# A change to a kernel

A Trainium2 kernel in Tile. Each change is traced through the code before it is run; then its result is given, and at the end why.

## The reference

~~~python
import numpy as np
import jax
import jax.numpy as jnp
def _softmax(x, axis=-1):
    return jax.nn.softmax(x, axis=axis)
def _gelu(x):
    return jax.nn.gelu(x, approximate=True)
def _silu(x):
    return jax.nn.silu(x)
def _sigmoid(x):
    return jax.nn.sigmoid(x)
def _layernorm(x, axis=-1, eps=1e-05):
    m = jnp.mean(x, axis=axis, keepdims=True)
    v = jnp.var(x, axis=axis, keepdims=True)
    return (x - m) / jnp.sqrt(v + eps)
def _scatter_add(tgt, idx, src, axis=0):
    return tgt.at[idx].add(src)
def _segment_sum(src, seg, n):
    return jax.ops.segment_sum(src, seg, n)
kernel_name = 'mk_adaln_d1_jaxref_r4_f00bca'
def setup_inputs(seed: int=0):
    np.random.seed(seed)
    _w = jnp.asarray
    def _L0_attn_setup():
        import jax, jax.numpy as jnp
        import numpy as np
        EPS = 1e-08
        def _combine(c1, c2):
            a1, b1 = c1
            a2, b2 = c2
            return (a1 * a2, a2 * b1 + b2)
        key = jax.random.key(seed)
        ks = jax.random.split(key, 5)
        B, S, D = (4, 512, 256)
        H = 2 * D
        x = jax.random.normal(ks[0], (B, S, D), dtype=jnp.float32)
        rms_scale = jnp.ones((D,), dtype=jnp.float32)
        split_scale = jax.random.uniform(ks[1], (D,), dtype=jnp.float32)
        W_K = jax.random.normal(ks[2], (D, H), dtype=jnp.float32) * D ** (-0.5)
        W_ugg = jax.random.normal(ks[3], (D, 3 * H), dtype=jnp.float32) * D ** (-0.5)
        W_out = jax.random.normal(ks[4], (H, D), dtype=jnp.float32) * H ** (-0.5)
        return {'x': x, 'rms_scale': rms_scale, 'split_scale': split_scale, 'W_K': W_K, 'W_ugg': W_ugg, 'W_out': W_out}
    _L0_attn_in = _L0_attn_setup()
    def _L0_ffn_setup():
        import jax, jax.numpy as jnp
        import numpy as np
        N_EMBED = 256
        FFN_HIDDEN = 1024
        NUM_EXPERTS = 8
        TOP_K = 2
        key = jax.random.key(seed)
        ks = jax.random.split(key, 8)
        d, f, E = (N_EMBED, FFN_HIDDEN, NUM_EXPERTS)
        s_d = 1.0 / np.sqrt(d)
        s_f = 1.0 / np.sqrt(f)
        return {'x': jax.random.normal(ks[0], (2, 512, d), dtype=jnp.float32), 'Wg': jax.random.uniform(ks[1], (d, E), jnp.float32, -s_d, s_d), 'bg': jax.random.uniform(ks[2], (E,), jnp.float32, -s_d, s_d), 'W1': jax.random.uniform(ks[3], (E, d, f), jnp.float32, -s_d, s_d), 'b1': jax.random.uniform(ks[4], (E, f), jnp.float32, -s_d, s_d), 'W2': jax.random.uniform(ks[5], (E, f, d), jnp.float32, -s_f, s_f), 'b2': jax.random.uniform(ks[6], (E, d), jnp.float32, -s_f, s_f)}
    _L0_ffn_in = _L0_ffn_setup()
    _L0_c = _w((lambda *s: np.random.randn(*s).astype(np.float32) * 0.05)(4, 256))
    _L0_wmod = _w((lambda *s: np.random.randn(*s).astype(np.float32) * 0.05)(256, 6 * 256) * 256 ** (-0.5))
    _d = {'L0_attn_x': _L0_attn_in['x'], 'L0_attn_rms_scale': _L0_attn_in['rms_scale'], 'L0_attn_split_scale': _L0_attn_in['split_scale'], 'L0_attn_W_K': _L0_attn_in['W_K'], 'L0_attn_W_ugg': _L0_attn_in['W_ugg'], 'L0_attn_W_out': _L0_attn_in['W_out'], 'L0_ffn_Wg': _L0_ffn_in['Wg'], 'L0_ffn_bg': _L0_ffn_in['bg'], 'L0_ffn_W1': _L0_ffn_in['W1'], 'L0_ffn_b1': _L0_ffn_in['b1'], 'L0_ffn_W2': _L0_ffn_in['W2'], 'L0_ffn_b2': _L0_ffn_in['b2'], 'L0_c': _L0_c, 'L0_wmod': _L0_wmod}
    _x0 = _d['L0_attn_x']
    _d['L0_attn_x'] = jax.random.normal(jax.random.fold_in(jax.random.key(seed), 1), (4, 1024, 256), dtype=_x0.dtype)
    del _x0
    return _d
def reference(L0_attn_x, L0_attn_rms_scale, L0_attn_split_scale, L0_attn_W_K, L0_attn_W_ugg, L0_attn_W_out, L0_ffn_Wg, L0_ffn_bg, L0_ffn_W1, L0_ffn_b1, L0_ffn_W2, L0_ffn_b2, L0_c, L0_wmod):
    def _L0_attn_ref(x, rms_scale, split_scale, W_K, W_ugg, W_out):
        import jax, jax.numpy as jnp
        import numpy as np
        EPS = 1e-08
        def _combine(c1, c2):
            a1, b1 = c1
            a2, b2 = c2
            return (a1 * a2, a2 * b1 + b2)
        B, S, D = x.shape
        residual = x
        norm = jnp.linalg.norm(x, axis=-1, keepdims=True) * D ** (-0.5)
        xn = rms_scale * x / (norm + EPS) * split_scale
        K = jax.nn.sigmoid(xn @ W_K)
        u, g_in, g_out = jnp.split(xn @ W_ugg, 3, axis=-1)
        u = u * jax.nn.sigmoid(g_in) * (1.0 - K)
        g_out = jax.nn.sigmoid(g_out)
        Kshift = jnp.concatenate([jnp.zeros_like(K[:, :1]), K[:, :-1]], axis=1)
        _, outputs = jax.lax.associative_scan(_combine, (Kshift, u), axis=1)
        y = outputs * g_out @ W_out
        return y + residual
    def _L0_ffn_ref(x, Wg, bg, W1, b1, W2, b2):
        import jax, jax.numpy as jnp
        import numpy as np
        N_EMBED = 256
        FFN_HIDDEN = 1024
        NUM_EXPERTS = 8
        TOP_K = 2
        gate_scores = jax.nn.softmax(x @ Wg + bg, axis=-1)
        topk_scores, topk_idx = jax.lax.top_k(gate_scores, TOP_K)
        topk_scores = topk_scores / (jnp.sum(topk_scores, axis=-1, keepdims=True) + 1e-08)
        onehot = jax.nn.one_hot(topk_idx, NUM_EXPERTS, dtype=x.dtype)
        combine_w = jnp.einsum('bsk,bske->bse', topk_scores, onehot)
        output = jnp.zeros_like(x)
        for e in range(NUM_EXPERTS):
            h = jax.nn.gelu(x @ W1[e] + b1[e])
            y = h @ W2[e] + b2[e]
            output = output + y * combine_w[..., e:e + 1]
        return output
    x = L0_attn_x
    mod = (_silu(L0_c) @ L0_wmod).reshape(L0_c.shape[0], 6, 1, -1)
    sa, ca, ga, sb, cb, gb = (mod[:, 0], mod[:, 1], mod[:, 2], mod[:, 3], mod[:, 4], mod[:, 5])
    ga = (2 * (ga >= 0) - 1) * jnp.maximum(jnp.abs(ga), 0.25)
    gb = (2 * (gb >= 0) - 1) * jnp.maximum(jnp.abs(gb), 0.25)
    h = _layernorm(x, axis=-1) * (1 + ca) + sa
    x = x + ga * _L0_attn_ref(h, L0_attn_rms_scale, L0_attn_split_scale, L0_attn_W_K, L0_attn_W_ugg, L0_attn_W_out)
    h = _layernorm(x, axis=-1) * (1 + cb) + sb
    x = x + gb * _L0_ffn_ref(h, L0_ffn_Wg, L0_ffn_bg, L0_ffn_W1, L0_ffn_b1, L0_ffn_W2, L0_ffn_b2)
    return x
_drawn_inputs = setup_inputs
def setup_inputs(seed=0):
    import zlib
    import numpy as np
    out = dict(_drawn_inputs(seed))
    spreads = {'L0_attn_rms_scale': (1.0, 0.6)}
    factors = {'L0_attn_split_scale': 4.433,
     'L0_attn_W_K': 8.0,
     'L0_ffn_bg': 8.0,
     'L0_ffn_b1': 25.42,
     'L0_ffn_b2': 8.0}
    for name, (base, spread) in spreads.items():
        noise = np.random.default_rng([zlib.crc32(name.encode()), seed]).standard_normal(out[name].shape)
        drawn = base * np.exp(spread * noise) if base else spread * noise
        out[name] = jnp.asarray(drawn.astype(out[name].dtype))
    for name, factor in factors.items():
        out[name] = (out[name] * factor).astype(out[name].dtype)
    return out
~~~

## The kernel

This version passes the check below. Parts that the changes do not touch are left out, as marked.

~~~python
from contextlib import ExitStack
import concourse.bass as bass
import concourse.tile as tile
from concourse import mybir
from concourse.bass import IndirectOffsetOnAxis, ds, ts
from concourse.masks import make_identity
from concourse._compat import with_exitstack
F32 = mybir.dt.float32
I32 = mybir.dt.int32
AF = mybir.ActivationFunctionType
ALU = mybir.AluOpType
AX = mybir.AxisListType
PSUM = bass.MemoryType.PSUM
# ... lines 14 to 33 left out
):
    nc = tc.nc
    P = 128
    B, S, D = x.shape
    H = W_out.shape[0]
    E, _, F = W1.shape
    T = B * S
    KC = D // P
    HC = H // P
    FC = F // P
    NT = S // P
    TB = 512
    NB = S // TB
    NCH = T // TB
    TPB = TB // P
    TK = 256
    HK = TK // P
    LN_EPS = 1e-5
    RMS_EPS = 1e-8
    TOPK_EPS = 1e-8
# ... lines 54 to 60 stand in the diff
    hx = dram.tile([T, 2 * D], F32, tag="hx", name="hx")
    n_places = E * T + TK
    lists = dram.tile([n_places, 2], I32, tag="lists", name="lists")
    rows = dram.tile([B, 6, D], F32, tag="rows", name="rows")
    b1d = dram.tile([E, P, FC], F32, tag="b1d", name="b1d")
    out_rows = out.rearrange("b s d -> (b s) d")
    const = ctx.enter_context(tc.tile_pool(name="const", bufs=1))
    apool = ctx.enter_context(tc.tile_pool(name="attn", bufs=1))
    deep = ctx.enter_context(tc.tile_pool(name="deep", bufs=2))
    work = ctx.enter_context(tc.tile_pool(name="work", bufs=3))
# ... lines 71 to 78 stand in the diff
            engines={
                mybir.EngineType.PE, mybir.EngineType.DVE,
                mybir.EngineType.Activation, mybir.EngineType.SP,
            }
        )
    )
# ... lines 85 to 93 stand in the diff
        X[c_] = {"x": xb}
    setup_ctx = ctx.enter_context(ExitStack())
    setup = setup_ctx.enter_context(tc.tile_pool(name="setup", bufs=1))
    c_sb = setup.tile([B, D], F32, tag="c", name="c_sb")
    wmod_sb = setup.tile([P, KC, 6 * D], F32, tag="wmod", name="wmod_sb")
    b1_sb = setup.tile([E * FC, P], F32, tag="b1", name="b1_sb")
    rms_sb = setup.tile([P, KC], F32, tag="rms", name="rms_sb")
    split_sb = setup.tile([P, KC], F32, tag="split", name="split_sb")
    rs_sb = const.tile([P, KC], F32, tag="rs", name="rs_sb")
    wg_sb = const.tile([P, KC, E], F32, tag="wg", name="wg_sb")
    bg_sb = const.tile([P, E], F32, tag="bg", name="bg_sb")
    wmod_r = wmod.rearrange("(k p) m -> p k m", p=P)
    wu_r = W_ugg.rearrange("(k p) h -> p k h", p=P)
# ... lines 107 to 124 stand in the diff
    nc.gpsimd.memset(ones, 1.0)
    before = const.tile([P, P], F32, tag="before", name="before")
    nc.gpsimd.affine_select(
        before, ones, [[1, P]], ALU.is_gt, 0.0, base=0, channel_multiplier=-1
    )
    rank_of = const.tile([P, NT, E], F32, tag="rank_of", name="rank_of")
    head = const.tile([P, E], F32, tag="head", name="head")
# ... lines 132 to 134 left out
    again = const.tile([P, E, NT], F32, tag="again", name="again")
    nc.gpsimd.memset(again, 1.0)
    nc.gpsimd.memset(again[:, :, 0:1], 0.0)
    count = const.tile([P, E], F32, tag="count", name="count")
    nc.gpsimd.memset(count, 0.0)
    token = const.tile([P, NT], F32, tag="token", name="token")
    nc.gpsimd.iota(
        token, [[P, NT]], base=0, channel_multiplier=1, allow_small_or_imprecise_dtypes=True
    )
    number = const.tile([P, NJ], F32, tag="number", name="number")
# ... lines 145 to 152 stand in the diff
    nc.gpsimd.iota(pre[:, :, 0], [[1, n_pre]], base=0, channel_multiplier=n_pre % P)
    expo = const.tile([P, 2, TPB], F32, tag="expo", name="expo")
    nc.gpsimd.memset(expo[:, 0, :], -0.5)
    nc.gpsimd.memset(expo[:, 1, :], 0.5)
    def clamp_gate(g, what: str):
        shape = [g.shape[0], D]
        size = setup.tile(shape, F32, tag="size", name=f"size{what}")
        sign = setup.tile(shape, F32, tag="sign", name=f"sign{what}")
        nc.vector.tensor_scalar(size, g, -1.0, 0.25, ALU.mult, ALU.max)
        nc.vector.tensor_max(size, size, g)
        nc.vector.tensor_scalar(sign, g, 0.0, 2.0, ALU.is_ge, ALU.mult)
# ... lines 164 to 180 stand in the diff
    scT = setup.tile([P, KC, B], F32, tag="scT", name="scT")
    pt = ps_tr.tile([P, TB], F32, tag="tr", name="pt_c")
    for k in range(KC):
        nc.tensor.transpose(pt[:, k * B : (k + 1) * B], sc[:, ts(k, P)], ident[:B, :B])
# ... lines 185 to 194 stand in the diff
        for k in range(KC):
            nc.tensor.matmul(
                pm[:, :w],
                lhsT=scB[:, k, :],
                rhs=wmod_sb[:, k, ds(i * TB, w)],
                start=(k == 0),
                stop=(k == KC - 1),
# ... lines 202 to 236 stand in the diff
        nc.vector.tensor_copy(b1T.rearrange("p e c -> p (e c)"), pb[:, : E * FC])
# ... lines 238 to 248 stand in the diff
            nc.scalar.dma_start(
# ... lines 250 to 291 stand in the diff
            for t in range(TPB):
                nc.tensor.transpose(pt[:, ts(t, P)], src[:, t, ts(k, P)], ident)
            if scales:
                nc.scalar.activation(dst[:, k, :], pt, AF.Copy, scale=rs_sb[:, k : k + 1])
            else:
                nc.scalar.copy(dst[:, k, :], pt)
    def a_turn(c_):
# ... lines 299 to 313 stand in the diff
                    ps,
                    lhsT=w[:, k, col : col + P],
                    rhs=hT[:, k, :],
# ... lines 317 to 353 stand in the diff
            X[c_]["py"].append(py)
            for t in range(2):
# ... lines 356 to 377 stand in the diff
            )
# ... lines 379 to 397 stand in the diff
        hT = deep.tile([P, KC, TB], F32, tag="hT2", name=f"hT2_{c_}", bufs=1)
        X[c_]["hT2"] = hT
        transposes(X[c_]["h2"], hT, f"f{c_}", False)
    sh = [P, NT, E]
    def wide(v):
        return v.unsqueeze(2).broadcast_to((P, NT, E))
    def over(v):
        return v.unsqueeze(1).broadcast_to((P, NT, E))
    R = {}
    def f_gate(c_):
        b, i = divmod(c_, NB)
        if i == 0:
            R[b] = {"p": small.tile(sh, F32, tag="p", name=f"p_{b}")}
        hT = X[c_]["hT2"]
        pl = ps_tr.tile([P, TPB, E], F32, tag="tr", name=f"pl_{c_}")
        for n in range(TPB):
            for k in range(KC):
                nc.tensor.matmul(
                    pl[:, n, :],
                    lhsT=hT[:, k, ts(n, P)],
                    rhs=wg_sb[:, k, :],
                    start=(k == 0),
                    stop=(k == KC - 1),
                )
        nc.vector.tensor_add(
# ... lines 423 to 429 stand in the diff
            in_=what,
            in_offset=None,
            bounds_check=E * T - 1,
            oob_is_err=False,
        )
        for other in scattered[kind]:
            tc.declare_no_dep(ins.ins, other.ins, reason="other places")
        if kind == "in" and not scattered[kind]:
            wait_for(ins, scattered["out"])
        scattered[kind].append(ins)
    def r_softmax(b):
        p = R[b]["p"]
# ... lines 442 to 453 stand in the diff
        key = small.tile(sh, F32, tag="key", name=f"key_{b}")
        top = small.tile([P, NT], F32, tag="top", name=f"top_{b}")
        for r in range(2):
            src = p if r == 0 else rest
            nc.vector.tensor_reduce(best[r], src, AX.X, ALU.max)
            nc.vector.tensor_tensor(key, src, wide(best[r]), ALU.is_equal)
            nc.vector.tensor_mul(key, key, rank_of)
            nc.vector.tensor_reduce(top, key, AX.X, ALU.max)
            nc.vector.tensor_tensor(pick[r], key, wide(top), ALU.is_equal)
            if r == 0:
                nc.vector.scalar_tensor_tensor(rest, pick[0], -2.0, p, ALU.mult, ALU.add)
        R[b].update(pick=pick, best=best, key=key)
        chose = small.tile(sh, F32, tag="chose", name=f"chose_{b}")
        nc.vector.tensor_add(chose, pick[0], pick[1])
        upto = small.tile([P, E, NT], F32, tag="upto", name=f"upto_{b}")
        by_e = small.tile([P, E, NT], F32, tag="by_e", name=f"by_e_{b}")
# ... lines 470 to 482 left out
        R[b].update(chose=chose, earlier=earlier, ended=ended)
# ... lines 484 to 492 left out
    def r_rank_pe(b):
        chose = R[b]["chose"]
        pr = ps_tr.tile([P, NT + 1, E], F32, tag="tr", name=f"pr_{b}")
        flat = pr[:, :NT, :].rearrange("p n e -> p (n e)")
        nc.tensor.matmul(
            flat, lhsT=before, rhs=chose.rearrange("p n e -> p (n e)"), start=True, stop=False
        )
        nc.tensor.matmul(
            flat, lhsT=ones, rhs=R[b]["earlier"].rearrange("p n e -> p (n e)"),
            start=False, stop=True,
        )
        nc.tensor.matmul(pr[:, NT, :], lhsT=ones, rhs=R[b]["ended"], start=True, stop=True)
        R[b]["pr"] = pr
    def r_place(b):
# ... lines 507 to 510 left out
        if b == 0:
# ... lines 512 to 514 left out
            at = small.tile(shn, F32, tag="at", name="at", bufs=1)
# ... lines 516 to 536 left out
        for r in range(2):
            place = small.tile([P, NT], F32, tag=f"place{r}", name=f"place{r}_{b}")
# ... lines 539 to 544 left out
    def blocks_of(shift: float):
        what = f"{int(shift)}"
# ... lines 547 to 556 left out
    def table(cum, step, lead, n, what):
        tab = small.tile([P, 2, n], I32, tag=f"tab{what}", name=f"tab{what}", bufs=1)
        past = small.tile([P, n, E], F32, tag="past", name=f"past{what}", bufs=1)
        who = small.tile([P, n], F32, tag="who", name=f"who{what}", bufs=1)
        at = small.tile([P, n], F32, tag="atb", name=f"atb{what}", bufs=1)
# ... lines 562 to 580 left out
    def early_table():
        nb = blocks_of(0.0)
        cum = up_to(nb, "e")
        tab = table(cum, nb, None, NE, "e")
        left = small.tile([P, E], F32, tag="left", name="left", bufs=1)
        nc.vector.tensor_sub(left, nb, cum)
        nc.vector.tensor_scalar(left, left, float(NE), 0.0, ALU.add, ALU.max)
        nc.vector.tensor_tensor(done[:, :E], left, nb, ALU.min)
        return tab
    def late_table():
        nb = blocks_of(float(TK - 1))
        nc.vector.tensor_sub(nb, nb, done[:, :E])
        cum = up_to(nb, "l")
        step = small.tile([P, E], F32, tag="step", name="step", bufs=1)
        nc.vector.tensor_sub(step, done[:, :E], done[:, 1:])
        nc.vector.tensor_add(step, step, nb)
        return table(cum, step, done[:, 0:1], NJ - NE, "l")
# ... lines 598 to 601 left out
    BK = {}
    pools = {}
    def seen(j: int):
        return EARLY_B * S if j < NE else T
    def fetch(j: int, tab, i: int):
# ... lines 607 to 611 left out
        at = nc.values_load(
# ... lines 613 to 616 left out
        with nc.allow_non_contiguous_dma(reason="pairs of a list"):
            ld = nc.sync.dma_start(out=ent, in_=by_block[at])
        hb, gathers = [], []
# ... lines 620 to 637 left out
        BK[j] = dict(ent=ent, hb=hb, w1=w1, w2=w2, bb=bb, b2b=b2b, ld=ld, gathers=gathers, acc=[])
    def wait_for(ins, others):
        for other in others:
            tc.add_manual_dep(
                ins.ins, other.ins.name,
                mybir.DependencyInfo(mybir.DependencyClass.Sync, mybir.DependencyReason.DATA),
                reason="all of it is there",
            )
    def b_turn(j: int):
        hb = BK[j]["hb"]
        pt = ps_tr.tile([P, KC, TK], F32, tag="tr", name=f"ptx_{j}")
        for k in range(KC):
            for t in range(HK):
                nc.tensor.transpose(pt[:, k, ts(t, P)], hb[t][:, ts(k, P)], ident)
        xT = xpool.tile([P, KC, TK], F32, tag="xT", name=f"xT_{j}")
        nc.vector.tensor_copy(xT, pt)
        BK[j]["xT"] = xT
    def b_up(j: int):
        w1, bb, xT = (BK[j][n] for n in ("w1", "bb", "xT"))
        g = xpool.tile([P, FC, TK], F32, tag="g", name=f"g_{j}", bufs=1)
        BK[j]["g"] = g
        for f2 in range(FC // 2):
            ph = ps_mm.tile([P, 2, TK], F32, tag="mm", name=f"ph_{j}_{f2}")
            for u in range(2):
                fc = 2 * f2 + u
                for k in range(KC):
                    nc.tensor.matmul(
                        ph[:, u, :],
                        lhsT=w1[:, k, ts(fc, P)],
                        rhs=xT[:, k, :],
# ... lines 668 to 673 stand in the diff
    def b_down(j: int):
        g, w2, b2b, ent, hb = (BK[j][n] for n in ("g", "w2", "b2b", "ent", "hb"))
        for t in range(HK):
            py = ps_y.tile([P, D], F32, tag="y", name=f"pye_{j}_{t}")
            for fc in range(FC):
                nc.tensor.matmul(
                    py,
                    lhsT=g[:, fc, ts(t, P)],
                    rhs=w2[:, fc, :],
                    start=(fc == 0),
                    stop=(fc == FC - 1),
                )
            yb = xpool.tile([P, D], F32, tag="yb", name=f"yb_{j}_{t}", bufs=4)
            nc.vector.tensor_add(yb, py, b2b)
            nc.vector.scalar_tensor_tensor(
                yb, yb, ent[:, t, 1:2].bitcast(F32), hb[t][:, D:], ALU.mult, ALU.mult
            )
            BK[j]["acc"].append(
                nc.gpsimd.indirect_dma_start(
                    out=out_rows[: seen(j)],
                    out_offset=IndirectOffsetOnAxis(ap=ent[:, t, 0:1], axis=0),
                    in_=yb, in_offset=None, bounds_check=seen(j) - 1, oob_is_err=True,
# ... lines 696 to 809 stand in the diff
        b_down(j)
# ... lines 811 to 817 stand in the diff
    "L0_attn_W_out", "L0_ffn_Wg", "L0_ffn_bg", "L0_ffn_W1", "L0_ffn_b1", "L0_ffn_W2", "L0_ffn_b2",
    "L0_c", "L0_wmod",
]
_OUTS = [((4, 1024, 256), "float32")]
def kernel(**inputs):
# ... lines 823 to 829 left out
    for name in _INS:
        a = _np.ascontiguousarray(inputs[name])
        arrays[f"in_{name}_dram"] = a
        args.append(nc.dram_tensor(f"in_{name}_dram", a.shape, _mybir.dt.from_np(a.dtype), kind="ExternalInput").ap())
    for i, (shape, dtype) in enumerate(_OUTS):
        dt = _mybir.dt.from_np(_np.dtype(dtype))
        args.append(nc.dram_tensor(f"out_{i}_dram", shape, dt, kind="ExternalOutput").ap())
# ... lines 837 to 839 left out
    got = tuple(r.results[0][f"out_{i}_dram"] for i in range(len(_OUTS)))
    return got[0]
~~~

## The check

Each version is built for the chip and then run in the instruction-level simulator with its race detector on. The run must end, and the outputs must be finite and agree with the reference within bounds. A version can fail by a data race, a semaphore race, a deadlock, NaN or inf, wrong values, a read of memory that it has not written, or a refusal by the build. The simulator fills memory that was never written with NaN and refuses most reads of bytes that still belong to an earlier tile. Tile gives a tile its slot at its first write; tiles of one tag take their slots in the order in which the code first writes them, while other ready work may be reordered; a deadlock over slots is found when the kernel is built.

## Change 1, to the kernel above

~~~diff
--- before.py
+++ after.py
@@ -54,7 +54,7 @@
     FAR = float(1 << 20)
     NJ = (2 * T + E * (TK - 1)) // TK
     BPE = T // TK
-    NE = 6
+    NE = 8
     EARLY_B = 2
     assert NE <= (2 * EARLY_B * S - E * (TK - 1)) // TK
     dram = ctx.enter_context(tc.tile_pool(name="dram", bufs=1, space=bass.MemoryType.DRAM))
@@ -71,8 +71,8 @@
     small = ctx.enter_context(tc.tile_pool(name="small", bufs=2))
     xpool = ctx.enter_context(tc.tile_pool(name="blocks", bufs=2))
     ps_tr = ctx.enter_context(tc.tile_pool(name="ps_tr", bufs=2, space=PSUM))
-    ps_mm = ctx.enter_context(tc.tile_pool(name="ps_mm", bufs=3, space=PSUM))
-    ps_y = ctx.enter_context(tc.tile_pool(name="ps_y", bufs=3, space=PSUM))
+    ps_mm = ctx.enter_context(tc.tile_pool(name="ps_mm", bufs=4, space=PSUM))
+    ps_y = ctx.enter_context(tc.tile_pool(name="ps_y", bufs=2, space=PSUM))
     order = ctx.enter_context(ExitStack())
     order.enter_context(
         tc.manual_schedule(
@@ -85,9 +85,14 @@
     wk_sb = apool.tile([P, KC, H], F32, tag="wk", name="wk_sb")
     wu_sb = apool.tile([P, KC, 3 * H], F32, tag="wu", name="wu_sb")
     wo_sb = apool.tile([P, HC, D], F32, tag="wo", name="wo_sb")
+    kts = [
+        [apool.tile([P, TB + 1], F32, tag=f"kt{i}{hc}", name=f"kt{i}{hc}") for hc in range(HC)]
+        for i in range(NB)
+    ]
+    ends = [apool.tile([P, TB], F32, tag=f"s{hc}", name=f"s{hc}") for hc in range(HC)]
     X = {}
     def load_x(c_: int, eng):
-        xb = deep.tile([P, TPB, D], F32, tag="x", name=f"x_{c_}", bufs=4)
+        xb = deep.tile([P, TPB, D], F32, tag="x", name=f"x_{c_}", bufs=5)
         b, i = divmod(c_, NB)
         src = x[b].rearrange("(n p) d -> p n d", p=P)
         eng.dma_start(out=xb, in_=src[:, ts(i, TPB), :])
@@ -107,18 +112,13 @@
     nc.sync.dma_start(out=c_sb, in_=c)
     load_x(0, nc.scalar)
     nc.sync.dma_start(out=wmod_sb[:, :, : 2 * D], in_=wmod_r[:, :, : 2 * D])
-    with nc.allow_non_contiguous_dma(reason="a few hundred elements, once"):
-        nc.scalar.dma_start(out=rms_sb, in_=rms_scale.rearrange("(k p) -> p k", p=P))
-        nc.scalar.dma_start(out=split_sb, in_=split_scale.rearrange("(k p) -> p k", p=P))
+    nc.sync.dma_start(out=wmod_sb[:, :, 2 * D :], in_=wmod_r[:, :, 2 * D :])
     nc.sync.dma_start(out=wk_sb, in_=W_K.rearrange("(k p) h -> p k h", p=P))
     for g in (1, 0, 2):
         nc.sync.dma_start(out=wu_sb[:, :, ts(g, H)], in_=wu_r[:, :, ts(g, H)])
-    nc.sync.dma_start(out=wmod_sb[:, :, 2 * D :], in_=wmod_r[:, :, 2 * D :])
+    load_x(1, nc.sync)
     nc.sync.dma_start(out=wo_sb, in_=W_out.rearrange("(c p) d -> p c d", p=P))
-    load_x(1, nc.sync)
-    nc.scalar.dma_start(out=b1_sb, in_=b1.rearrange("e (c p) -> (e c) p", p=P))
-    nc.scalar.dma_start(out=wg_sb, in_=Wg.rearrange("(k p) e -> p k e", p=P))
-    nc.scalar.dma_start(out=bg_sb, in_=bg.rearrange("(o e) -> o e", o=1).broadcast_to((P, E)))
+    load_x(2, nc.sync)
     ident = const.tile([P, P], F32, tag="ident", name="ident")
     make_identity(nc, ident)
     ones = const.tile([P, P], F32, tag="ones", name="ones")
@@ -145,8 +145,8 @@
     nc.gpsimd.iota(
         number, [[1, NJ]], base=0, channel_multiplier=0, allow_small_or_imprecise_dtypes=True
     )
-    edge = const.tile([P, HC], F32, tag="edge", name="edge")
-    carry = const.tile([P, HC], F32, tag="carry", name="carry")
+    for hc in range(HC):
+        nc.gpsimd.memset(kts[0][hc][:, 0:1], 0.0)
     n_pre = n_places // P
     pre = setup.tile([P, n_pre, 2], I32, tag="pre", name="pre")
     nc.gpsimd.memset(pre, 0)
@@ -164,17 +164,23 @@
         nc.vector.scalar_tensor_tensor(g, sign, -1.0, size, ALU.add, ALU.mult)
     def stats(xb, what: str):
         st = small.tile([P, TPB, 6], F32, tag="st", name=f"st_{what}")
-        mv = small.tile([P, TPB, 2], F32, tag="mv", name=f"mv_{what}")
-        rstd = small.tile([P, TPB], F32, tag="rstd", name=f"rstd_{what}")
-        nmr = small.tile([P, TPB], F32, tag="nmr", name=f"nmr_{what}")
+        mv = small.tile([P, TPB, 2], F32, tag="mv", name=f"mv_{what}", bufs=4)
+        rstd = small.tile([P, TPB], F32, tag="rstd", name=f"rstd_{what}", bufs=4)
         for n in range(TPB):
             nc.vector.bn_stats(st[:, n, :], xb[:, n, :])
         for n in range(TPB):
             nc.vector.bn_aggr(mv[:, n, :], st[:, n, :])
         nc.vector.tensor_scalar_add(rstd, mv[:, :, 1], LN_EPS)
         nc.gpsimd.tensor_tensor(rstd, rstd, expo[:, 0, :], ALU.pow)
-        nc.vector.scalar_tensor_tensor(nmr, mv[:, :, 0], -1.0, rstd, ALU.mult, ALU.mult)
-        return rstd, nmr
+        return mv, rstd
+    def modulated(dst, xb, st, scale, shift, n):
+        mv, rstd = st
+        nc.vector.scalar_tensor_tensor(
+            dst[:, n, :], xb[:, n, :], mv[:, n, 0:1], scale, ALU.subtract, ALU.mult
+        )
+        nc.vector.scalar_tensor_tensor(
+            dst[:, n, :], dst[:, n, :], rstd[:, n : n + 1], shift, ALU.mult, ALU.add
+        )
     sc = setup.tile([B, D], F32, tag="sc", name="sc")
     nc.scalar.activation(sc, c_sb, AF.Sigmoid)
     nc.vector.tensor_mul(sc, sc, c_sb)
@@ -185,10 +191,9 @@
     nc.vector.tensor_copy(scT.rearrange("p k b -> p (k b)"), pt[:, : KC * B])
     scB = setup.tile([P, KC, P], F32, tag="scB", name="scB")
     nc.vector.tensor_copy(scB, scT[:, :, 0:1].broadcast_to((P, KC, P)))
-    md0 = deep.tile([P, 5, D], F32, tag="md", name="md_0")
+    mda = deep.tile([P, 2, D], F32, tag="mda", name="mda_0")
+    mdf = deep.tile([P, 3, D], F32, tag="mdf", name="mdf_0")
     X[0]["stats"] = stats(X[0]["x"], "a0")
-    nc.vector.tensor_mul(rs_sb, rms_sb, split_sb)
-    nc.vector.tensor_single_scalar(pre[:, :, 0], pre[:, :, 0], P - 1, ALU.bitwise_and)
     def first_rows(i: int):
         w = min(TB, 5 * D - i * TB)
         pm = ps_mm.tile([P, TB], F32, tag="mm", name=f"pm0_{i}")
@@ -202,35 +207,38 @@
             )
         return pm
     pm = first_rows(0)
-    nc.vector.tensor_scalar_add(md0[:, 1, :], pm[:, D:], 1.0)
-    nc.scalar.copy(md0[:, 0, :], pm[:, :D])
+    nc.vector.tensor_scalar_add(mda[:, 1, :], pm[:, D:], 1.0)
+    nc.scalar.copy(mda[:, 0, :], pm[:, :D])
+    pm = first_rows(1)
+    nc.scalar.copy(mdf[:, 0:2, :].rearrange("p r d -> p (r d)"), pm)
+    pm = first_rows(2)
+    nc.scalar.activation(mdf[:, 2, :], pm[:, :D], AF.Identity, bias=ones[:, 0:1])
+    rows_sb = setup.tile([B, 6, D], F32, tag="rows_sb", name="rows_sb")
+    for i in range(6 * D // TB):
+        pm = ps_mm.tile([P, TB], F32, tag="mm", name=f"pm_{i}")
+        for k in range(KC):
+            nc.tensor.matmul(
+                pm[:B, :],
+                lhsT=scT[:, k, :],
+                rhs=wmod_sb[:, k, ts(i, TB)],
+                start=(k == 0),
+                stop=(k == KC - 1),
+            )
+        nc.scalar.copy(rows_sb[:, 2 * i : 2 * i + 2, :].rearrange("b r d -> b (r d)"), pm[:B, :])
+    with nc.allow_non_contiguous_dma(reason="a few hundred elements, once"):
+        nc.scalar.dma_start(out=rms_sb, in_=rms_scale.rearrange("(k p) -> p k", p=P))
+        nc.scalar.dma_start(out=split_sb, in_=split_scale.rearrange("(k p) -> p k", p=P))
+    def other_loads():
+        nc.scalar.dma_start(out=b1_sb, in_=b1.rearrange("e (c p) -> (e c) p", p=P))
+        nc.scalar.dma_start(out=wg_sb, in_=Wg.rearrange("(k p) e -> p k e", p=P))
+        nc.scalar.dma_start(out=bg_sb, in_=bg.rearrange("(o e) -> o e", o=1).broadcast_to((P, E)))
     def other_rows():
-        for i in (1, 2):
-            pm = first_rows(i)
-            nc.vector.tensor_copy(md0[:, 2 * i, :], pm[:, :D])
-            if i == 1:
-                nc.vector.tensor_copy(md0[:, 3, :], pm[:, D:])
-        nc.vector.tensor_scalar_add(md0[:, 4, :], md0[:, 4, :], 1.0)
-        clamp_gate(md0[:, 2, :], "0")
-        rows_sb = setup.tile([B, 6, D], F32, tag="rows_sb", name="rows_sb")
-        for i in range(6 * D // TB):
-            pm = ps_mm.tile([P, TB], F32, tag="mm", name=f"pm_{i}")
-            for k in range(KC):
-                nc.tensor.matmul(
-                    pm[:B, :],
-                    lhsT=scT[:, k, :],
-                    rhs=wmod_sb[:, k, ts(i, TB)],
-                    start=(k == 0),
-                    stop=(k == KC - 1),
-                )
-            nc.vector.tensor_copy(
-                rows_sb[:, 2 * i : 2 * i + 2, :].rearrange("b r d -> b (r d)"), pm[:B, :]
-            )
         for j in (1, 4):
             nc.vector.tensor_scalar_add(rows_sb[:, j, :], rows_sb[:, j, :], 1.0)
         for j in (2, 5):
             clamp_gate(rows_sb[:, j, :], f"r{j}")
         nc.sync.dma_start(out=rows, in_=rows_sb)
+        nc.vector.tensor_single_scalar(pre[:, :, 0], pre[:, :, 0], P - 1, ALU.bitwise_and)
         b1T = setup.tile([P, E, FC], F32, tag="b1T", name="b1T")
         pb = ps_tr.tile([P, TB], F32, tag="tr", name="pt_b1")
         nc.tensor.transpose(pb[:, : E * FC], b1_sb, ident[: E * FC, : E * FC])
@@ -238,11 +246,15 @@
         nc.scalar.dma_start(out=lists.rearrange("(p r) c -> p r c", p=P), in_=pre)
         with nc.allow_non_contiguous_dma(reason="rows of 32 bytes, once"):
             nc.scalar.dma_start(out=b1d.rearrange("e p c -> p e c"), in_=b1T)
-    MD = {0: md0}
-    def load_md(b: int):
-        md = deep.tile([P, 5, D], F32, tag="md", name=f"md_{b}")
-        nc.sync.dma_start(out=md, in_=rows[b : b + 1, :5, :].broadcast_to((P, 5, D)))
-        MD[b] = md
+    MDA, MDF = {0: mda}, {0: mdf}
+    def load_mda(b: int):
+        if b < B:
+            MDA[b] = deep.tile([P, 2, D], F32, tag="mda", name=f"mda_{b}")
+            nc.sync.dma_start(out=MDA[b], in_=rows[b : b + 1, :2, :].broadcast_to((P, 2, D)))
+    def load_mdf(b: int):
+        if b < B:
+            MDF[b] = deep.tile([P, 3, D], F32, tag="mdf", name=f"mdf_{b}")
+            nc.sync.dma_start(out=MDF[b], in_=rows[b : b + 1, 2:5, :].broadcast_to((P, 3, D)))
     hx_stores, hx_gates, x1_stores = [], [], []
     def store_gb(b: int):
         hx_gates.append(
@@ -250,42 +262,45 @@
                 out=hx[ts(b, S), D:], in_=rows[b, 5:6, :].broadcast_to((S, D))
             )
         )
-    def wide_row(md, j):
-        return md[:, j, :].unsqueeze(1).broadcast_to((P, TPB, D))
-    def norm(dst, xb, st):
-        rstd, nmr = st
-        for n in range(TPB):
-            nc.scalar.activation(
-                dst[:, n, :], xb[:, n, :], AF.Identity,
-                bias=nmr[:, n : n + 1], scale=rstd[:, n : n + 1],
-            )
+    def wide_row(row):
+        return row.unsqueeze(1).broadcast_to((P, TPB, D))
+    WO = {}
+    def scale_out(b: int):
+        WO[b] = deep.tile([P, HC, D], F32, tag="wob", name=f"wo_{b}", bufs=1)
+        nc.vector.tensor_mul(
+            WO[b], wo_sb, MDF[b][:, 0, :].unsqueeze(1).broadcast_to((P, HC, D))
+        )
     def a_stats(c_):
         X[c_]["stats"] = stats(X[c_]["x"], f"a{c_}")
-    def a_norm(c_):
-        h = deep.tile([P, TPB, D], F32, tag="h", name=f"h_{c_}", bufs=3)
-        X[c_]["h"] = h
-        norm(h, X[c_]["x"], X[c_]["stats"])
     def a_mod(c_):
-        h, md = X[c_]["h"], MD[c_ // NB]
-        nc.vector.tensor_mul(h, h, wide_row(md, 1))
-        nc.gpsimd.tensor_add(h, h, wide_row(md, 0))
+        h = deep.tile([P, TPB, D], F32, tag="h", name=f"h_{c_}")
+        u = work.tile([P, TPB, D], F32, tag="u", name=f"u_{c_}", bufs=1)
+        X[c_].update(h=h, u=u)
+        md = MDA[c_ // NB]
+        for n in range(TPB):
+            modulated(h, X[c_]["x"], X[c_]["stats"], md[:, 1, :], md[:, 0, :], n)
     def a_square(c_):
-        h = X[c_]["h"]
+        h, u = X[c_]["h"], X[c_]["u"]
         ss = small.tile([P, TPB], F32, tag="ss", name=f"ss_{c_}")
         X[c_]["ss"] = ss
         for n in range(TPB):
-            sq = work.tile([P, D], F32, tag="sq", name=f"sq_{c_}_{n}", bufs=2)
-            nc.scalar.activation(sq, h[:, n, :], AF.Square, accum_out=ss[:, n : n + 1])
-    def a_scale(c_):
-        h, ss = X[c_]["h"], X[c_]["ss"]
+            nc.scalar.activation(
+                u[:, n, :], h[:, n, :], AF.Square, accum_out=ss[:, n : n + 1]
+            )
+    def a_root(c_):
+        ss = X[c_]["ss"]
         nc.vector.tensor_scalar(ss, ss, 1.0 / D, 1e-30, ALU.mult, ALU.max)
         nc.gpsimd.tensor_tensor(ss, ss, expo[:, 1, :], ALU.pow)
+    def a_scale(c_):
+        h, ss, u = X[c_]["h"], X[c_]["ss"], X[c_]["u"]
         nc.vector.tensor_scalar_add(ss, ss, RMS_EPS)
         nc.vector.reciprocal(ss, ss)
-        u = work.tile([P, TPB, D], F32, tag="u", name=f"u_{c_}", bufs=1)
-        X[c_]["u"] = u
         for n in range(TPB):
             nc.vector.tensor_scalar_mul(u[:, n, :], h[:, n, :], ss[:, n : n + 1])
+    def a_skip(c_):
+        h, xb = X[c_]["h"], X[c_]["x"]
+        nc.gpsimd.tensor_mul(h, h, wide_row(MDF[c_ // NB][:, 0, :]))
+        nc.gpsimd.tensor_add(xb, xb, h)
     def transposes(src, dst, what, scales):
         for k in range(KC):
             pt = ps_tr.tile([P, TB], F32, tag="tr", name=f"pt{what}_{k}")
@@ -299,15 +314,16 @@
         hT = deep.tile([P, KC, TB], F32, tag="hT", name=f"hT_{c_}")
         X[c_]["hT"] = hT
         transposes(X[c_]["u"], hT, f"a{c_}", True)
-    def project_pe(c_, hc):
+    def project(c_, hc, mid=()):
         hT = X[c_]["hT"]
-        if hc == 0:
-            X[c_]["z"] = deep.tile([P, HC, TB], F32, tag="z", name=f"z_{c_}")
-        got = {}
-        for w, col, what in (
-            (wk_sb, hc * P, "k"), (wu_sb, H + hc * P, "gi"),
-            (wu_sb, hc * P, "u"), (wu_sb, 2 * H + hc * P, "go"),
-        ):
+        part = c_ % NB
+        X[c_].setdefault("z", [])
+        z = work.tile([P, TB], F32, tag="z", name=f"z_{c_}_{hc}", bufs=6)
+        X[c_]["z"].append(z)
+        kt = kts[part][hc]
+        nu = work.tile([P, TB], F32, tag="nu", name=f"nu_{c_}_{hc}", bufs=2)
+        go = work.tile([P, TB], F32, tag="go", name=f"go_{c_}_{hc}", bufs=2)
+        def product(w, col, what):
             ps = ps_mm.tile([P, TB], F32, tag="mm", name=f"p{what}_{c_}_{hc}")
             for k in range(KC):
                 nc.tensor.matmul(
@@ -317,37 +333,26 @@
                     start=(k == 0),
                     stop=(k == KC - 1),
                 )
-            got[what] = ps
-            if what == "k":
-                kt = work.tile([P, TB + 1], F32, tag="kt", name=f"kt_{c_}_{hc}")
-                got["kt"] = kt
-                if c_ % NB == 0:
-                    nc.gpsimd.memset(kt[:, 0:1], 0.0)
-                else:
-                    nc.gpsimd.tensor_copy(kt[:, 0:1], edge[:, hc : hc + 1])
-                nc.scalar.activation(kt[:, 1:], ps, AF.Sigmoid)
-                if c_ % NB < NB - 1:
-                    nc.gpsimd.tensor_copy(edge[:, hc : hc + 1], kt[:, TB:])
-            elif what == "gi":
-                nu = work.tile([P, TB], F32, tag="nu", name=f"nu_{c_}_{hc}")
-                got["nu"] = nu
-                nc.scalar.activation(nu, ps, AF.Sigmoid)
-            elif what == "u":
-                nc.vector.tensor_mul(got["nu"], got["nu"], ps)
-            else:
-                go = work.tile([P, TB], F32, tag="go", name=f"go_{c_}_{hc}", bufs=2)
-                got["go"] = go
-                nc.scalar.activation(go, ps, AF.Sigmoid)
-        kt, nu, go = got["kt"], got["nu"], got["go"]
-        sc_t = work.tile([P, TB], F32, tag="s", name=f"s_{c_}_{hc}", bufs=2)
+            return ps
+        ps = product(wk_sb, hc * P, "k")
+        nc.scalar.activation(kt[:, 1:], ps, AF.Sigmoid)
+        if part < NB - 1:
+            nc.scalar.activation(kts[part + 1][hc][:, 0:1], ps[:, TB - 1 :], AF.Sigmoid)
+        nc.scalar.activation(nu, product(wu_sb, H + hc * P, "gi"), AF.Sigmoid)
+        for step in mid:
+            step()
+        nc.vector.tensor_mul(nu, nu, product(wu_sb, hc * P, "u"))
+        nc.scalar.activation(go, product(wu_sb, 2 * H + hc * P, "go"), AF.Sigmoid)
         nc.vector.scalar_tensor_tensor(nu, kt[:, 1:], 1.0, nu, ALU.subtract, ALU.mult)
-        first = 0.0 if c_ % NB == 0 else carry[:, hc : hc + 1]
-        nc.vector.tensor_tensor_scan(sc_t, kt[:, :TB], nu, first, ALU.mult, ALU.subtract)
-        if c_ % NB < NB - 1:
-            nc.gpsimd.tensor_copy(carry[:, hc : hc + 1], sc_t[:, TB - 1 :])
-        nc.vector.tensor_mul(X[c_]["z"][:, hc, :], sc_t, go)
+        if part < NB - 1:
+            s_ = ends[hc]
+        else:
+            s_ = work.tile([P, TB], F32, tag="s", name=f"s_{c_}_{hc}", bufs=2)
+        first = 0.0 if part == 0 else ends[hc][:, TB - 1 :]
+        nc.vector.tensor_tensor_scan(s_, kt[:, :TB], nu, first, ALU.mult, ALU.subtract)
+        nc.vector.tensor_mul(z, s_, go)
     def o_pe(c_):
-        z = X[c_]["z"]
+        z, wo = X[c_]["z"], WO[c_ // NB]
         X[c_]["py"] = []
         for q in range(TPB // 2):
             py = ps_y.tile([P, 2, D], F32, tag="y", name=f"pya_{c_}_{q}")
@@ -356,22 +361,17 @@
                 for hc in range(HC):
                     nc.tensor.matmul(
                         py[:, t, :],
-                        lhsT=z[:, hc, ts(2 * q + t, P)],
-                        rhs=wo_sb[:, hc, :],
+                        lhsT=z[hc][:, ts(2 * q + t, P)],
+                        rhs=wo[:, hc, :],
                         start=(hc == 0),
                         stop=(hc == HC - 1),
                     )
     def o_resid(c_):
-        h, xb, md = X[c_]["h"], X[c_]["x"], MD[c_ // NB]
+        xb = X[c_]["x"]
         b, i = divmod(c_, NB)
-        ga = md[:, 2, :].unsqueeze(1).broadcast_to((P, 2, D))
-        last = c_ == NCH - 1
         for q in range(TPB // 2):
             at = ds(2 * q, 2)
-            hr, xr = h[:, at, :], xb[:, at, :]
-            nc.vector.tensor_add(hr, hr, X[c_]["py"][q])
-            (nc.vector if last else nc.gpsimd).tensor_mul(hr, hr, ga)
-            nc.gpsimd.tensor_add(xr, xr, hr)
+            nc.vector.tensor_add(xb[:, at, :], xb[:, at, :], X[c_]["py"][q])
         x1_stores.append(
             nc.sync.dma_start(
                 out=out[b].rearrange("(n p) d -> p n d", p=P)[:, ts(i, TPB), :], in_=xb
@@ -379,19 +379,35 @@
         )
     def f_stats(c_):
         X[c_]["stats"] = stats(X[c_]["x"], f"f{c_}")
+    def f_shift(c_):
+        mv, rstd = X[c_]["stats"]
+        nmr = small.tile([P, TPB], F32, tag="nmr", name=f"nmr_{c_}")
+        X[c_]["nmr"] = nmr
+        nc.vector.scalar_tensor_tensor(nmr, mv[:, :, 0], -1.0, rstd, ALU.mult, ALU.mult)
     def f_norm(c_):
-        h = deep.tile([P, TPB, D], F32, tag="h2", name=f"h2_{c_}")
-        X[c_]["h2"] = h
-        norm(h, X[c_]["x"], X[c_]["stats"])
+        h, xb, nmr, (_, rstd) = new_h2(c_), X[c_]["x"], X[c_]["nmr"], X[c_]["stats"]
+        for n in range(TPB):
+            nc.scalar.activation(
+                h[:, n, :], xb[:, n, :], AF.Identity,
+                bias=nmr[:, n : n + 1], scale=rstd[:, n : n + 1],
+            )
+    def new_h2(c_):
+        X[c_]["h2"] = deep.tile([P, TPB, D], F32, tag="h2", name=f"h2_{c_}")
+        return X[c_]["h2"]
     def f_mod(c_):
-        h, md = X[c_]["h2"], MD[c_ // NB]
+        h, md = X[c_]["h2"], MDF[c_ // NB]
+        nc.vector.tensor_mul(h, h, wide_row(md[:, 2, :]))
+        nc.gpsimd.tensor_add(h, h, wide_row(md[:, 1, :]))
+    def f_mod_alone(c_):
+        h, md = new_h2(c_), MDF[c_ // NB]
+        for n in range(TPB):
+            modulated(h, X[c_]["x"], X[c_]["stats"], md[:, 2, :], md[:, 1, :], n)
+    def f_store(c_):
         b, i = divmod(c_, NB)
-        nc.vector.tensor_mul(h, h, wide_row(md, 4))
-        nc.gpsimd.tensor_add(h, h, wide_row(md, 3))
         hx_stores.append(
             nc.sync.dma_start(
                 out=hx[ts(b, S), :D].rearrange("(n p) d -> p n d", p=P)[:, ts(i, TPB), :],
-                in_=h,
+                in_=X[c_]["h2"],
             )
         )
     def f_turn(c_):
@@ -423,7 +439,13 @@
             R[b]["p"][:, ts(i, TPB), :], pl, bg_sb.unsqueeze(1).broadcast_to((P, TPB, E))
         )
     scattered = {"out": [], "in": []}
+    waiting = []
     def scatter(place, what, kind):
+        waiting.append((place, what, kind))
+    def drain(n: int):
+        for _ in range(min(n, len(waiting))):
+            scatter_now(*waiting.pop(0))
+    def scatter_now(place, what, kind):
         ins = nc.gpsimd.indirect_dma_start(
             out=lists[:, :],
             out_offset=IndirectOffsetOnAxis(ap=place, axis=0),
@@ -442,12 +464,14 @@
         m = small.tile([P, NT], F32, tag="m", name=f"m_{b}")
         nc.vector.tensor_reduce(m, p, AX.X, ALU.max)
         nc.vector.tensor_sub(p, p, wide(m))
-        nc.scalar.activation(p, p, AF.Exp)
+    def r_exp(b):
+        nc.scalar.activation(R[b]["p"], R[b]["p"], AF.Exp)
+    def r_pick(b):
+        p = R[b]["p"]
+        m = small.tile([P, NT], F32, tag="m", name=f"m2_{b}")
         nc.vector.tensor_reduce(m, p, AX.X, ALU.add)
         nc.vector.reciprocal(m, m)
         nc.vector.tensor_mul(p, p, wide(m))
-    def r_pick(b):
-        p = R[b]["p"]
         pick = [small.tile(sh, F32, tag=f"pick{r}", name=f"pick{r}_{b}") for r in range(2)]
         best = [small.tile([P, NT], F32, tag=f"best{r}", name=f"best{r}_{b}") for r in range(2)]
         rest = small.tile(sh, F32, tag="rest", name=f"rest_{b}")
@@ -668,6 +692,8 @@
                         start=(k == 0),
                         stop=(k == KC - 1),
                     )
+            for u in range(2):
+                fc = 2 * f2 + u
                 nc.scalar.activation(
                     g[:, fc, :], ph[:, u, :], AF.Gelu_apprx_tanh, bias=bb[:, fc : fc + 1]
                 )
@@ -696,114 +722,141 @@
                     compute_op=ALU.add,
                 )
             )
-    a_norm(0)
     a_mod(0)
     a_square(0)
+    a_root(0)
+    a_stats(1)
+    nc.vector.tensor_mul(rs_sb, rms_sb, split_sb)
     a_scale(0)
     a_turn(0)
+    clamp_gate(mdf[:, 0, :], "0")
     tab = {}
     for c_ in range(NCH):
-        nxt, prv = c_ + 1, c_ - 1
-        more, was = nxt < NCH, prv >= 0
-        b = c_ // NB
-        if c_ + 2 < NCH:
-            load_x(c_ + 2, nc.sync)
+        nxt, prv, old = c_ + 1, c_ - 1, c_ - 2
+        more, was, been = nxt < NCH, prv >= 0, old >= 0
+        b, part = divmod(c_, NB)
+        route = old // NB if been and old % NB == NB - 1 else None
+        placed = (c_ - 3) // NB if c_ >= 3 and (c_ - 3) % NB == NB - 1 else None
+        if c_ + 3 < NCH:
+            load_x(c_ + 3, nc.sync)
         if more:
-            a_stats(nxt)
-        project_pe(c_, 0)
-        if c_ == 0:
-            other_rows()
-            load_md(1)
-            setup_ctx.close()
-            pools["w"] = ctx.enter_context(tc.tile_pool(name="weights", bufs=2))
-        if more:
-            a_norm(nxt)
-        if c_ >= 2:
-            f_gate(c_ - 2)
+            a_mod(nxt)
+        if placed is not None:
+            r_place(placed)
+        project(c_, 0, [lambda: a_square(nxt)] if more else [])
+        drain(4)
+        a_skip(c_)
         if was:
             o_pe(prv)
             o_resid(prv)
+        if been:
+            f_turn(old)
+        if part == NB - 1:
+            load_mdf(b + 1)
+        if c_ == 0:
+            other_loads()
+            other_rows()
+        if part == 0:
+            scale_out(b)
         if more:
-            a_mod(nxt)
-        route = c_ >= 3 and c_ % NB == NB - 1
-        if route:
-            r_softmax((c_ - 2) // NB)
-        project_pe(c_, 1)
+            a_root(nxt)
         if was:
             f_stats(prv)
-            f_norm(prv)
-        if more:
-            a_square(nxt)
+        if placed == EARLY_B - 1:
+            tab["e"] = early_table()
+        project(c_, 1)
+        drain(4)
+        if been:
+            f_gate(old)
+        if part == 0:
+            if c_ == 0:
+                setup_ctx.close()
+                pools["w"] = ctx.enter_context(tc.tile_pool(name="weights", bufs=2))
+            load_mda(b + 1)
+            if c_ == 0:
+                load_mdf(1)
         if more:
             a_scale(nxt)
+        else:
+            fetch(0, tab["e"], 0)
+            wait_for(BK[0]["ld"], scattered["out"] + scattered["in"])
+            fetch(1, tab["e"], 1)
         if was:
-            f_mod(prv)
-        if route:
-            r_pick((c_ - 2) // NB)
-        if not more:
-            fetch(0, tab["e"], 0)
-            fetch(1, tab["e"], 1)
-            wait_for(BK[0]["ld"], scattered["out"] + scattered["in"])
-        project_pe(c_, 2)
+            f_shift(prv)
+        if route is not None:
+            r_softmax(route)
+        project(
+            c_, 2,
+            ([lambda: f_norm(prv)] if was else [])
+            + ([lambda: r_exp(route)] if route is not None else []),
+        )
+        drain(4)
         if more:
             a_turn(nxt)
         else:
             b_turn(0)
-        if c_ % NB == NB - 1 and b + 2 < B:
-            load_md(b + 2)
-        if c_ % NB == 0:
+        if part == 0:
             store_gb(b)
-        project_pe(c_, 3)
+        if c_ + 2 < NCH:
+            a_stats(c_ + 2)
         if was:
-            f_turn(prv)
-        if route:
-            rb = (c_ - 2) // NB
-            r_rank_pe(rb)
-            r_place(rb)
-            if rb == EARLY_B - 1:
-                tab["e"] = early_table()
+            f_mod(prv)
+            f_store(prv)
+        if route is not None:
+            r_pick(route)
+        project(c_, 3)
+        drain(4)
+        if route is not None:
+            r_rank_pe(route)
     last = NCH - 1
-    f_gate(last - 1)
+    drain(len(waiting))
+    f_turn(last - 1)
     b_up(0)
     b_turn(1)
+    r_place(B - 2)
+    o_pe(last)
+    f_gate(last - 1)
+    o_resid(last)
+    f_stats(last)
     b_down(0)
     fetch(2, tab["e"], 2)
-    o_pe(last)
-    o_resid(last)
-    f_stats(last)
+    drain(4)
+    f_mod_alone(last)
+    f_store(last)
     b_up(1)
-    f_norm(last)
+    f_turn(last)
     b_turn(2)
-    f_mod(last)
     b_down(1)
     fetch(3, tab["e"], 3)
-    f_turn(last)
+    drain(6)
+    f_gate(last)
+    r_softmax(B - 1)
     b_up(2)
-    f_gate(last)
+    r_exp(B - 1)
     b_turn(3)
-    r_softmax(B - 1)
+    drain(6)
+    r_pick(B - 1)
+    r_rank_pe(B - 1)
     b_down(2)
-    fetch(4, tab["e"], 4)
-    r_pick(B - 1)
-    b_up(3)
-    r_rank_pe(B - 1)
-    fetch(5, tab["e"], 5)
-    r_place(B - 1)
-    tab["l"] = late_table()
-    b_turn(4)
-    b_down(3)
+    for j in range(4, NE):
+        fetch(j, tab["e"], j)
+        if j == 4:
+            r_place(B - 1)
+        elif j == 5:
+            tab["l"] = late_table()
+        b_up(j - 1)
+        b_turn(j)
+        drain(8)
+        b_down(j - 1)
+    drain(len(waiting))
     def late(j: int):
         if j < NJ:
             fetch(j, tab["l"], j - NE)
-    late(6)
-    wait_for(BK[6]["ld"], scattered["in"])
-    for ins in BK[6]["gathers"]:
+    late(NE)
+    wait_for(BK[NE]["ld"], scattered["in"])
+    for ins in BK[NE]["gathers"]:
         wait_for(ins, hx_stores + hx_gates)
-    b_up(4)
-    b_turn(5)
-    b_down(4)
-    late(7)
-    for j in range(5, NJ):
+    for j in range(NE - 1, NJ):
         b_up(j)
         if j + 1 < NJ:
             b_turn(j + 1)
@@ -811,7 +864,7 @@
         if j == NE:
             for ins in BK[j]["acc"]:
                 wait_for(ins, x1_stores)
-        late(j + 3)
+        late(j + 2)
     order.close()
 _INS = [
     "L0_attn_x", "L0_attn_rms_scale", "L0_attn_split_scale", "L0_attn_W_K", "L0_attn_W_ugg",
~~~

### Trace

**Step 1. Hunks in order.**
- `NE` goes 6→8. `ps_mm` goes 3→4 and `ps_y` 3→2.
- `kts` and `ends` are added to `apool`, and tag `x` goes 4→5.
- Setup loads are reordered. `edge`/`carry` become memsets of `kts[0]`.
- `stats` returns `mv, rstd` (bufs 4), and `modulated` is new.
- `md` splits into `mda` (rows 0–1) and `mdf` (rows 2–4). First rows go through ScalarE, and `rows_sb` is built earlier.
- `scale_out`, `a_skip`, `a_root`, `f_shift`, `f_mod_alone` and `f_store` are new.
- `project` uses per-tile `z` (bufs 6).
- Scatters are queued and drained.
- Softmax is split into three parts, and the gelu loop is split.
- The main loop and tail are reordered, and `late(j + 3)` becomes `late(j + 2)`.

**Step 2. Constants.** Here T=4096, S=1024, E=8 and TK=256. The assert bound is (4096−2040)//256 = 8, so `NE = 8` is allowed. Batches 0 and 1 give 4096 pairs, and the full blocks number at least (4096−2040)/256 = 8.03, hence 9, so eight early blocks exist. NJ is 39 and the late table has 31 entries. PSUM is 2+4+2 = 8 banks, which is exactly the eight the Trainium skill gives.

**Step 3. Arithmetic of the gate.** The old code formed x + ga·(y+h). The new code does `tensor_mul(h, h, wide_row(MDF[..][:, 0, :]))`, adds that to `xb`, and then adds `py`, computed from `wo*ga`. The result is the same.

For batch 0, `first_rows(1)` fills mdf 0:2 (ga, sb). `first_rows(2)` has width 1280−1024 = 256 and adds `ones[:, 0:1]` to cb. `clamp_gate(mdf[:, 0, :], "0")` is traced before `a_skip(0)` and `scale_out(0)`. Other batches take rows 2:5 after the `(1, 4)` and `(2, 5)` edits and the store to `rows`. `modulated` gives (x−m)(1+c)·rstd+s, which is correct.

**Step 4. Scan state.** For part 0, column 0 of `kts[0][hc]` is zeroed once and only `kt[:, 1:]` is rewritten, so it stays 0 for chunks 2, 4 and 6. For part 1, column 0 is the sigmoid of `ps[:, TB - 1 :]`, the last K of part 0. `first` reads `ends[hc][:, TB - 1 :]`, written by the part-0 scan with the same hc. Chunk 2 overwrites `ends` only after the chunk 1 readers, which Tile tracks. No missing writer here.

**Step 5. Slot lifetimes.**
- `x`, 5 slots: trip c loads x_{c+3} and needs x_{c−2}. Its last readers are `f_norm(c-2)` and the store, both in trip c−1.
- `h`, 2 slots: h_{c+1} needs h_{c−1}, finished by `a_skip(c-1)`.
- `u`, 1 slot: `a_square(nxt)` waits for `a_turn(c)` from the previous trip.
- `z`: four of prv plus one is 5 of 6, then `o_pe(prv)` frees four before `project(c_, 1)`.
- `wob`, 1 slot: in trip 2, `o_pe(1)` reads `WO[0]` before `scale_out(1)` writes.
- `y`: `o_pe` takes both slots and `o_resid` frees them before `b_down(0)`.
- `h2`: h2_7 needs h2_5, transposed in trip 7 and stored in trip 6.
- `mda`: `load_mda(2)` in trip 2 needs mda_0, last read by `a_mod(1)` in trip 0.

**Step 6. Is `load_mdf(1)` issued twice?** Yes: in trip 0 by `if c_ == 0: load_mdf(1)`, and in trip 1 by `load_mdf(b + 1)` with b=0. The tag has two slots, and mdf_0 is live until `f_mod(1)` in trip 2. The second copy becomes `MDF[1]`, and `scale_out(1)` reads it on VectorE before `f_mod(1)`. If the second copy had to take mdf_0's slot, that would be a cycle.

The first mdf_1 has no reader, so its release depends only on its own DMA. Slots come from a free pool, so the second copy can take that freed slot. The duplicate is wasted work and not a block. Trip 3 loads mdf_2 after mdf_0 is free, and trip 5 loads mdf_3 after mdf_1 is free.

**Step 7. `pr_b` held across the tail.** `r_rank_pe(2)` ends trip 7, and `r_place(B - 2)` comes after `f_turn(6)` and `b_turn(1)`. One `tr` slot stays held while three tiles pass through the other. ScalarE empties the `f_turn` tiles, and VectorE copies `ptx_1` before it reaches `r_place`. With a free pool, one slot suffices. `r_rank_pe(0)` is followed in trip 4 by `a_mod` and `r_place(0)`, with no `tr` use between. `pr_3` likewise meets only `b_down(2)` and `fetch(4)` before its `r_place`.

**Step 8. Deferred scatters.** The lines that queue them are left out. Two ranks and NT=8 columns suggest 16 "in" scatters per batch. Batch 0 is pushed in trip 4 and drained in fours. Batch 1 is pushed in trip 6 and drained by its end, before trip 7's `wait_for(BK[0]["ld"], ...)`. Batch 2 drains 4+6+6 = 16 before `r_place(3)`, so its place tiles are read in time. The final `drain(len(waiting))` precedes `late(NE)` and its wait on `scattered["in"]`. FIFO order keeps "out" before the first "in". Scatters of later batches land after the full early blocks, so reads of early blocks remain valid.

**Step 9. Fetches.** `fetch(4)` follows `b_down(2)`, and each later j follows `b_down(j-2)`. `late(8)` follows `b_down(6)`, and `late(9)` follows `b_down(7)`. Two weight slots fit. `if j == NE` still meets j=8 in a loop starting at 7, so the `x1_stores` waits are kept, and the gathers of block 8 wait for `hx_stores + hx_gates`. `early_table` runs in trip 6 after `r_place(1)`, and trip 7 uses it.

**Step 10. Setup.** rms/split DMAs are traced before `rs_sb`. `b1_sb`, `wg_sb` and `bg_sb` are loaded in trip 0, before `pb` and the first `f_gate` in trip 2. `setup_ctx.close()` comes after `other_rows()`, the last user. The ScalarE queue issues the b1 load before the `pre` store, so no loop forms with PE and VectorE.

**Step 11. Engine legality.** New GpSimd operations (`a_skip`, memsets) touch SBUF only. VectorE instructions such as `tensor_add(xb, xb, py)` and `tensor_mul(nu, nu, ps)` have one PSUM input each. Gelu now follows all four matmuls of its `ph` bank, and each group of two completes before the other starts in that bank.

**Step 12. Space.** Growth is kts 8×2080 + ends 8192 + x 4096 + wob 4096 bytes. Against that, h saves 4096, z 4096, kt about 6200, nu 2048 and sq 2048. The net is near +15 KiB. Visible parts: apool 45312, deep 63488, work 28672. The weight, gather and small tiles are partly left out, so a total cannot be formed. A rough estimate is just under 208 KiB, and this remains the main open risk.

**Step 13. Weighing.** No certain fault was found. The riskiest new access is the second `mdf_1` write in trip 1, closed by the free-pool release of the unread first copy. If that reading failed, a deadlock would come first; after it stands a refusal for space. The forecast is that the version passes.

Verdict before the run: it passes the check (chance of passing: 69 in 100).

### Result

The version passed the check.

## Why change 1 passed

A near version gave wrong values:

~~~text
output 0 (4, 1024, 256): relative error 8.392e-02 (under 2e-2 is asked for); farthest at (0, 79, 186): 4.128145694732666 for 5.196595668792725
~~~

From that version to this one:

~~~diff
--- before.py
+++ after.py
@@ -234,5 +234,4 @@
         nc.scalar.dma_start(out=bg_sb, in_=bg.rearrange("(o e) -> o e", o=1).broadcast_to((P, E)))
     def other_rows():
-        clamp_gate(mdf[:, 0, :], "0")
         for j in (1, 4):
             nc.vector.tensor_scalar_add(rows_sb[:, j, :], rows_sb[:, j, :], 1.0)
@@ -731,4 +730,5 @@
     a_scale(0)
     a_turn(0)
+    clamp_gate(mdf[:, 0, :], "0")
     tab = {}
     for c_ in range(NCH):
~~~

The easiest place to break is the gate row of batch 0. `mdf[:, 0, :]` is filled raw by `first_rows(1)` and becomes the reference's clamped `ga` only through `clamp_gate(mdf[:, 0, :], "0")`. The change adds an earlier reader: `a_skip(0)`, which multiplies `h` by `MDF[0][:, 0, :]` in trip 0, right after `project(0, 0)`. `scale_out(0)` reads the same row later in that trip. In this version the clamp is written before the loop, ahead of both.

The near version called it first in `other_rows()`, which trip 0 reaches after `a_skip(0)` and before `scale_out(0)`. The skip term of chunk 0 then used the raw gate, while the `wo` term and chunk 1 used the clamped one. The message fits: finite values, relative error 8.392e-02, farthest at batch 0, row 79, inside chunk 0's rows 0 to 511. No race is reported; Tile keeps conflicting tracked accesses in traced order, so the read simply comes before the write.

The rule is Tile's: a reader gets what the writes traced before it left. The kernel before the change also clamped inside `other_rows()`; it was protected because the only readers of that gate row, `o_resid(0)` and `o_resid(1)`, ran in trips 1 and 2.

The trace in hindsight. The forecast was right. Step 3 decided it: the clamp "is traced before `a_skip(0)` and `scale_out(0)`", exactly the order the near version lacked, though step 13 ranked another access as riskiest. Step 1 is false at "First rows go through ScalarE": `mda[:, 1, :]` is written by `nc.vector.tensor_scalar_add`. The counts in steps 2, 5, 7 and 9 recompute, and so do the three pool sums of step 12; its listed terms net to about 14500 bytes, which is 14.2 KiB where it says "near +15 KiB".

Step 6 rested on a guess about slot release; the pass settles that the doubled `load_mdf(1)` does not block the build. Step 8's sixteen scatters and block contents rest on left-out lines. Step 12's total was an estimate; the pass settles that it fits. None of this is settled for a chip (not run).

To carry over. When a change adds an earlier reader of a tile that is edited in place, check that the edit is traced before that reader, and not only before the readers that existed already.
